# A change to a kernel

A Trainium2 kernel in raw Bass. Each change is traced through the code before it is run; then its result is given, and at the end why.

## The inputs

From the reference program:

~~~python
kernel_name = 'mk_adj_resnorm_d4_adj_r2_d7a6da'
~~~

The reference program's inputs, by name, type and shape:

~~~text
x: float32 [128, 64, 256]
adj: float32 [128, 64, 64]
nodemask: bool [128, 64]
L0_gnn_W_qkv: float32 [256, 1536]
L0_gnn_W_out: float32 [512, 256]
L0_gnn_b_out: float32 [256]
L1_gnn_W: float32 [256, 512]
L2_gnn_W1: float32 [512, 256]
L2_gnn_b1: float32 [512]
L2_gnn_gamma: float32 [512]
L2_gnn_beta: float32 [512]
L2_gnn_W2: float32 [256, 512]
L2_gnn_b2: float32 [256]
L3_gnn_Wqk: float32 [256, 256]
L3_gnn_bqk: float32 [256]
L3_gnn_Wl: float32 [256, 256]
L3_gnn_bl: float32 [256]
L3_gnn_Wr: float32 [256, 256]
L3_gnn_Wd: float32 [256, 1]
L3_gnn_bd: float32 [256]
~~~

## The kernel

This version passes the check below. Parts that the changes do not touch are left out, as marked.

~~~python
from contextlib import ExitStack
import concourse.bass as bass
from concourse import mybir
ALU = mybir.AluOpType
ACT = mybir.ActivationFunctionType
AX = mybir.AxisListType
F32 = mybir.dt.float32
F32R = mybir.dt.float32r
BF16 = mybir.dt.bfloat16
U8 = mybir.dt.uint8
P = 128
N = 64
D = 256
B = 128
H = 8
DH = 64
HID = 512
T = 4
GRP = B * N // (T * P)
TOK = T * P
C = D // P
HP = H // 2
HC = HID // P
NBIAS = HID + 3 * D
EPS_LN = 1e-5
MIX = 0.33
BIG = 2.0 ** 120
SCHEDULE = [
# ... lines 29 to 44 left out
FILLS = {"graph_a": ["ht"], "graph_b": ["cnt"], "graph_c": ["sym"], "graph_m": ["meanT"], "graph_d": ["gT"],
# ... lines 46 to 48 left out
BANK = {}
PER_BANK = [0] * 8
# ... lines 51 to 62 left out
BEFORE = {}
# ... lines 64 to 66 left out
READ_OUT = {
# ... lines 68 to 73 left out
PER = {
# ... lines 75 to 85 left out
    "spread_hi": 2, "spread_lo": 2, "relu_ready": 4, "stats_h": 4, "mv_h": 4, "var_h": 4, "rstd_h": 4, "h_ready": 4,
    "hT_hi": 4, "hT_lo": 4, "down_ready": 2,
    "sum2_ready": 2, "stats2": 4, "mv2": 4, "var2": 2, "rstd2": 2, "x3_ready": 2,
    "z_ready": 2, "gate_ready": 2, "xg_ready": 2, "turn3_hi": 2, "turn3_lo": 2, "qk_tanh": 2, "qk_hi": 2,
    "qk_lo": 2,
    "sim_ready": 1, "simsum": 1, "simeps": 1, "simrec": 1, "s_ready": 1, "sT_ready": 1, "agg3_hi": 2, "agg3_lo": 2,
    "sum3_ready": 2, "stats3": 4, "mv3": 4, "var3": 2, "rstd3": 2, "x4_ready": 2,
}
def graph_layers(nc, x, x_t, adj, adj_row0, mask_rows, wqkv, w_out, b_out, w_mean_t, w1_t, b1, gamma_c, beta_c, w2_t, b2,
                 wqk_t, bqk_c, wl_t, bl, wr_t, wd_r, bd_r, ident_c, ones3_c, mrow_c, out):
    with ExitStack() as ctx:
        def sb(name, shape, dt=F32):
            return ctx.enter_context(nc.sbuf_tensor(name, shape, dt))
        def split(name, shape):
            return [sb(name + "_hi", shape, F32R), sb(name + "_lo", shape, F32R)]
        def part(pair, *at):
            return [p[at] for p in pair]
        wq = split("wq", [P, C, H * DH])
        wk = split("wk", [P, C, H * DH])
        wv = split("wv", [P, C, H * DH])
        wo = split("wo", [P, HP, D])
        wm = split("wm", [P, 2 * C, D])
        w1 = split("w1", [P, C, HID])
        w2 = split("w2", [P, HC, D])
        wqk = split("wqk", [P, C, D])
        wlr = split("wlr", [P, 2 * C, D])
# ... lines 112 to 120 left out
        gam = sb("gam", [P, HC])
        bet = sb("bet", [P, HC])
        bqk = sb("bqk", [P, C])
# ... lines 124 to 139 left out
        prob = sb("prob", [P, T, HP, 2, N])
# ... lines 141 to 144 left out
        pT = sb("pT", [P, 2, HP, P])
# ... lines 146 to 151 left out
        meanA = sb("meanA", [P, T, P])
        meanT = sb("meanT", [P, T, P])
        hT0 = sb("hT0", [P, T, P])
        bhT = sb("bhT", [P, T, P])
        cntm = sb("cntm", [P, T])
        be = sb("be", [P, T])
# ... lines 158 to 164 left out
        hT = split("hT", [P, HC, TOK])
        x1T = part(hT, slice(None), slice(0, C))
        aggT = part(hT, slice(None), slice(C, 2 * C))
        qkT = x1T
        agg3 = aggT
        spT = split("spT", [P, C, TOK])
        xgT = spT
        r = sb("r", [P, T, HID])
        qkraw = r[:, 0:C, :]
        yw = sb("yw", [P, T, D])
        gate = r[:, C:2 * C, :].rearrange("p a (b d) -> p (a b) d", d=D)
        xg = yw
# ... lines 177 to 187 left out
        rstd = [sb(f"rstd{i}", [P, T]) for i in range(5)]
        def lent(ap, n, m):
            return ap.rearrange("p (c n) -> p c n", n=m)[:, 0:n, :]
        def flat(ap):
            return ap.rearrange("p t n -> p (t n)")
        probf = prob[:, :, :, :, :].rearrange("p t h e n -> p (t h e n)")
        raw_q, raw_k, raw_v = r[:, 0:2, :], r[:, 2:4, :], lent(flat(xl[1][:, :, :]), C, HID)
        raw_o, raw_m, raw_1 = xl[2][:, :, :], yw[:, :, :], lent(flat(xl[0][:, :, :]), C, HID)
        raw_2 = lent(probf[:, 0:HC * D], HC, D)
        raw_lr = lent(pT[:, :, :, :].rearrange("p t a n -> p (t a n)"), HC, D)
        raw_qk = lent(flat(hT0[:, :, :]), C, D)
        biasrow = probf[0:1, HC * D:HC * D + HID + 2 * D]
        trow = flat(meanT[0:1, :, :])[:, 0:D]
        rem = [flat(gmat[0:1, :, :]), flat(gT[0:1, :, :])]
        bank = [ctx.enter_context(nc.psum_tensor(f"bank{i}", [P, 512], F32)) for i in range(8)]
        SEM = {n: ctx.enter_context(nc.semaphore(n)) for n in PER}
        full = [ctx.enter_context(nc.semaphore(f"bank{i}_full")) for i in range(8)]
        weights_in = ctx.enter_context(nc.semaphore("weights_in"))
        qkv_in = ctx.enter_context(nc.semaphore("qkv_in"))
        bias_in = ctx.enter_context(nc.semaphore("bias_in"))
        t_full = ctx.enter_context(nc.semaphore("t_full"))
        t_ready = ctx.enter_context(nc.semaphore("t_ready"))
        bias_ready = ctx.enter_context(nc.semaphore("bias_ready"))
        weights_ready = ctx.enter_context(nc.semaphore("weights_ready"))
        early_in = ctx.enter_context(nc.semaphore("early_in"))
        zero_ready = ctx.enter_context(nc.semaphore("zero_ready"))
        parted = ctx.enter_context(nc.semaphore("parted"))
        setup_dve = ctx.enter_context(nc.semaphore("setup_dve"))
        def count(sem, g, k, back=0):
            n = g * PER[sem] + (k - back * PER[sem])
            return (zero_ready, 4) if isinstance(n, int) and n <= 0 else (SEM[sem], n)
        def apart(eng, g):
            if not isinstance(g, int):
                eng.sem_inc(parted, 1)
        def unit(k):
            return prob[:, k - k % 2:k - k % 2 + 2, :, k % 2, :]
        def rows_of(ap):
            return ap.rearrange("p t h n -> p (t h) n")
        def bank_of(fill, i):
            return bank[BANK[(fill, i)][0]]
        def filled(fill, i, g, back=0):
            b, c = BANK[(fill, i)]
            n = g * PER_BANK[b] + (c + 1 - back * PER_BANK[b])
            return (zero_ready, 4) if isinstance(n, int) and n <= 0 else (full[b], n)
        def emptied(fill, i, g):
            b, (f, j), back = BEFORE[(fill, i)]
            if f in ("s_even", "s_odd"):
                return count("shift_ready", g, 2 * j + 1 + (f == "s_odd"), back)
            return count(READ_OUT[f], g, j + 1, back)
        def now_full(ins, fill, i):
            ins.then_inc(full[BANK[(fill, i)][0]], 1)
# ... lines 239 to 247 left out
        def run(steps, n, a, b, c):
            group = {"N": n, "A": a, "B": b, "C": c}
            for stream, name, i in SCHEDULE:
                if group[stream] is not None and name in steps:
                    steps[name](group[stream], i)
# ... lines 253 to 260 left out
        def _(sp):
            sp.dma_start(mcst[:, :], mrow_c).then_inc(early_in, 16)
            sp.dma_start(ident[:, :], ident_c).then_inc(early_in, 16)
            sp.dma_start(onesf[:, :], ones3_c).then_inc(early_in, 16)
            wqkv_v = wqkv.rearrange("(c k) (h i d) -> i c k h d", k=P, h=H, i=3)
            def load(n, a, b):
                if n is not None:
                    sp.wait_ge(*count("xT_lo", n, 2, 1))
                    for c in range(C):
                        sp.dma_start(xTin[:, c, :], xT_g[n][:, c, :]).then_inc(SEM["xT_in"], 16)
                if a is not None:
                    sp.wait_ge(*count("mask_rows", a, 2, 1))
                    apart(sp, a)
                    sp.dma_start(masks[:, :], mask_g[a]).then_inc(SEM["mask_in"], 16)
                    sp.wait_ge(*count("mix_sum", a, 1, 1))
                    sp.dma_start(adjA[:, :, :], adj_g[a]).then_inc(SEM["adjA_in"], 16)
                    sp.wait_ge(*count("sum0_ready", a, 2, 1))
                    sp.dma_start(xin[:, :, :], x_g[a]).then_inc(SEM["x_in"], 16)
                if b is not None:
                    sp.wait_ge(*count("meanA_ready", b, 1, 1))
                    sp.wait_ge(*count("sim_ready", b, 1, 1))
                    if isinstance(b, int) and b == 0:
                        sp.wait_ge(zero_ready, 1)
                    for h in range(2):
                        sp.dma_start(adjB[h * N:(h + 1) * N, :, h * N:(h + 1) * N],
                                     adj_h[b, h]).then_inc(SEM["adjB_in"], 16)
            def store(b):
                for i in range(2):
                    sp.wait_ge(*count("x4_ready", b, i + 1))
                    sp.dma_start(out_g[b][:, 2 * i:2 * i + 2, :], xl[3][:, 2 * i:2 * i + 2, :]).then_inc(SEM["out_done"], 16)
            load(0, None, None)
            for i, w in enumerate((raw_q, raw_k, raw_v)):
                for c in range(C):
                    sp.dma_start(w[:, c, :].rearrange("p (h d) -> p h d", h=H), wqkv_v[i, c]).then_inc(qkv_in, 16)
            for dst, src in ((raw_2, w2_t), (raw_o, w_out), (raw_m, w_mean_t), (raw_1, w1_t), (raw_qk, wqk_t),
                             (raw_lr[:, 0:C, :], wl_t), (raw_lr[:, C:2 * C, :], wr_t)):
                sp.dma_start(dst, src.rearrange("(c k) n -> k c n", k=P)).then_inc(weights_in, 16)
            sp.dma_start(bqk[:, :], bqk_c).then_inc(weights_in, 16)
            sp.dma_start(row0[:, :], adj_row0).then_inc(weights_in, 16)
            load(1, 0, None)
            load(2, 1, 0)
            with sp.Fori(1, GRP - 2) as g:
                load(g + 2, g + 1, g)
                store(g - 1)
            load(None, GRP - 1, GRP - 2)
            store(GRP - 3)
            load(None, None, GRP - 1)
            store(GRP - 2)
            store(GRP - 1)
            sp.wait_ge(*count("out_done", GRP - 1, 32))
        @block.gpsimd
        def _(pool):
# ... lines 313 to 318 left out
            def bias_parts(src, lo, n):
                at = slice(lo, lo + n)
                first, second = rem[0][:, 0:n], rem[1][:, 0:n]
                before = split_steps[0]
                split_steps[0] += 6
                pool.tensor_copy(bias3[0:1, at], src).then_inc(bias_ready, 1)
                pool.wait_ge(bias_ready, before + 1)
                pool.tensor_tensor(first, src, bias3[0:1, at], ALU.subtract).then_inc(bias_ready, 1)
                pool.wait_ge(bias_ready, before + 2)
                pool.tensor_copy(bias3[32:33, at], first).then_inc(bias_ready, 1)
                pool.wait_ge(bias_ready, before + 3)
                pool.tensor_copy(second, bias3[32:33, at]).then_inc(bias_ready, 1)
                pool.wait_ge(bias_ready, before + 4)
                pool.tensor_tensor(second, first, second, ALU.subtract).then_inc(bias_ready, 1)
                pool.wait_ge(bias_ready, before + 5)
                pool.tensor_copy(bias3[64:65, at], second).then_inc(bias_ready, 1)
                pool.wait_ge(bias_ready, before + 6)
            pool.wait_ge(bias_in, 16 * 8)
            bias_parts(biasrow[:, 0:HID], 0, HID)
            bias_parts(biasrow[:, HID:HID + 2 * D], HID, 2 * D)
            def keys(g, i):
                if isinstance(g, int) and g == 0 and i == 1:
                    pool.wait_ge(t_ready, 1)
                    bias_parts(trow, HID + 2 * D, D)
            def residual(g, i):
                pool.wait_ge(*count("x_in", g, 16))
                pool.tensor_tensor(xin[:, :, :], xin[:, :, :],
                                   bout[:, :].rearrange("p (a d) -> p a d", a=1).broadcast_to([P, T, D]),
                                   ALU.add).then_inc(SEM["xb_ready"], 1)
            def inv_root(g, layer, name, lo, hi, k):
                pool.wait_ge(*count(f"mv{name}", g, hi))
                n = "_h" if layer == 4 else str(layer)
                apart(pool, g)
                pool.tensor_scalar(var[layer][:, lo:hi], mv[layer][:, lo:hi, 1], EPS_LN, None,
                                   ALU.add).then_inc(SEM[f"var{n}"], 1)
                pool.wait_ge(*count(f"var{n}", g, k + 1))
                pool.tensor_tensor(rstd[layer][:, lo:hi], var[layer][:, lo:hi], negh[:, lo:hi],
                                   ALU.pow).then_inc(SEM[f"rstd{n}"], 1)
            def graph_a(g, i):
                pool.wait_ge(*count("rdeg_ready", g, 1))
                pool.wait_ge(*count("adjB_in", g, 32))
                pool.wait_ge(*filled("meanT", 0, g, 1))
                pool.tensor_tensor(meanA[:, :, :], adjB[:, :, :],
                                   rdeg[:, :].rearrange("p (t a) -> p t a", a=1).broadcast_to([P, T, P]),
                                   ALU.mult).then_inc(SEM["meanA_ready"], 1)
            def graph_b(g, i):
                pool.wait_ge(*count("be_ready", g, 1))
                pool.wait_ge(*count("ht_ready", g, 1))
                pool.tensor_tensor(bhT[:, :, :], hT0[:, :, :],
                                   be[:, :].rearrange("p (t a) -> p t a", a=1).broadcast_to([P, T, P]),
                                   ALU.mult).then_inc(SEM["bht_ready"], 1)
            def gate_argument(g, i):
                pool.wait_ge(*filled("turn_h", HC - 1, g))
                pool.tensor_tensor(gate[:, :, :], wd[:, :].rearrange("p (a d) -> p a d", a=1).broadcast_to([P, T, D]),
                                   deg[:, :].rearrange("p (t a) -> p t a", a=1).broadcast_to([P, T, D]),
                                   ALU.mult).then_inc(SEM["z_ready"], 1)
                pool.wait_ge(*count("z_ready", g, 1))
                pool.tensor_tensor(gate[:, :, :], gate[:, :, :],
                                   bd[:, :].rearrange("p (a d) -> p a d", a=1).broadcast_to([P, T, D]),
                                   ALU.add).then_inc(SEM["z_ready"], 1)
            def split_low(g, i):
                for c in range(C):
                    pool.wait_ge(*count("xT_hi", g, c + 1))
                    pool.tensor_tensor(xT[1][:, c, :], xTin[:, c, :], xT[0][:, c, :].bitcast(F32),
                                       ALU.subtract).then_inc(SEM["xT_lo"], 1)
            steps = {
                "mask": residual, "k": keys, "graph_a": graph_a, "graph_b": graph_b, "gate": gate_argument, "split_low": split_low,
                "out0": lambda g, i: inv_root(g, 0, "0", 2 * i, 2 * i + 2, i),
                "mean": lambda g, i: inv_root(g, 1, "1", 2 * i, 2 * i + 2, i),
                "hyper": lambda g, i: inv_root(g, 2, "2", 2 * i, 2 * i + 2, i),
# ... lines 389 to 393 left out
        def _(act):
            def row(ap, n=P):
                return ap.rearrange("(a n) -> a n", a=1).broadcast_to([n, ap.shape[0]])
            act.dma_start(gam[:, :], gamma_c).then_inc(bias_in, 16)
            act.dma_start(bet[:, :], beta_c).then_inc(bias_in, 16)
            act.dma_start(biasrow[:, 0:HID], row(b1, 1)).then_inc(bias_in, 16)
            act.dma_start(biasrow[:, HID:HID + D], row(b2, 1)).then_inc(bias_in, 16)
            act.dma_start(biasrow[:, HID + D:HID + 2 * D], row(bl, 1)).then_inc(bias_in, 16)
            act.dma_start(bout[:, :], row(b_out)).then_inc(bias_in, 16)
            act.dma_start(wd[:, :], row(wd_r)).then_inc(bias_in, 16)
            act.dma_start(bd[:, :], row(bd_r)).then_inc(bias_in, 16)
            def split(g, i):
                for c in range(C):
                    act.wait_ge(*count("xT_in", g, 32))
                    act.wait_ge(*filled("v", T - 1, g, 1))
                    act.activation(xT[0][:, c, :], xTin[:, c, :], ACT.Copy).then_inc(SEM["xT_hi"], 1)
            def copy_out(g, fill, i, dst, ready, func=ACT.Copy, **kw):
                act.wait_ge(*filled(fill, i, g))
                src = bank_of(fill, i)
                act.activation(dst, src[:, :], func, **kw).then_inc(SEM[ready], 1)
            def mixmat(g, i):
                act.wait_ge(*count("adjA_in", g, 16))
                act.activation(expA[:, :, :], adjA[:, :, :], ACT.Exp, scale=-1.0).then_inc(SEM["expA_ready"], 1)
            def val(g, i):
                act.wait_ge(*filled("v", i, g))
                src = bank_of("v", i)[:, :].rearrange("n (p e d) -> n e p d", e=2, d=DH)
                for gr in range(2):
                    for e in range(2):
                        ins = act.activation(v[e * N:(e + 1) * N, i, gr, :, :], src[gr * N:(gr + 1) * N, e], ACT.Copy)
                ins.then_inc(SEM["v_ready"], 1)
            def shift(g, k):
                act.wait_ge(*count("shift_ready", g, k + 1))
                act.activation(rows_of(unit(k)), rows_of(unit(k)), ACT.Exp,
                               scale=float(DH) ** -0.5).then_inc(SEM["exp_ready"], 1)
            def pv(g, i):
                act.wait_ge(*filled("oT", i, g))
                src = bank_of("oT", i)
                ins = act.activation(oT[0][:, :, (i % 2) * P:(i % 2 + 1) * P],
                                     src[:, :].rearrange("p (a n) -> p a n", a=HP), ACT.Copy)
                ins.then_inc(SEM["oT_hi"], 1)
            def graph_a(g, i):
                act.wait_ge(*filled("ht", 0, g))
                src = bank_of("ht", 0)
                ins = act.activation(flat(hT0[:, :, :]), src[:, 0:T * P // 2].bitcast(BF16), ACT.Copy)
                ins.then_inc(SEM["ht_ready"], 1)
            def up(g, i):
                copy_out(g, "up", i, r[:, i, :], "relu_ready", ACT.Relu)
            def down(g, i):
                copy_out(g, "down", i, flat(yw[:, 2 * i:2 * i + 2, :]), "down_ready")
            def hyper(g, i):
                act.wait_ge(*count("z_ready", g, 2))
                act.activation(gate[:, 2 * i:2 * i + 2, :], gate[:, 2 * i:2 * i + 2, :], ACT.Tanh,
                               scale=0.5).then_inc(SEM["gate_ready"], 1)
            def qk(g, i):
                copy_out(g, "qk", i, qkraw[:, i, :], "qk_tanh", ACT.Tanh, scale=0.25, bias=bqk[:, i:i + 1])
            steps = {
                "split": split, "mixmat": mixmat, "v": val, "shift": shift, "pv": pv, "graph_a": graph_a, "up": up,
                "down": down, "hyper": hyper, "qk": qk,
# ... lines 452 to 466 left out
        def _(dve):
            done = [0]
            def setup(ins):
                done[0] += 1
                ins.then_inc(setup_dve, 1)
                dve.wait_ge(setup_dve, done[0])
# ... lines 473 to 475 left out
            done[0] = 2
            def split_weight(pair, src):
                setup(dve.tensor_copy(pair[0][:, :, :], src))
                dve.tensor_tensor(pair[1][:, :, :], src, pair[0][:, :, :].bitcast(F32),
                                  ALU.subtract).then_inc(weights_ready, 1)
            dve.wait_ge(qkv_in, 16 * 3 * C)
            split_weight(wq, raw_q)
            split_weight(wk, raw_k)
            split_weight(wv, raw_v)
            def other_weights():
                dve.wait_ge(weights_in, 16 * 9)
                dve.wait_ge(bias_in, 16 * 8)
                dve.wait_ge(t_full, 1)
                dve.tensor_copy(trow, bank[7][0:1, 0:D]).then_inc(t_ready, 1)
                for c in range(HC):
                    ins = dve.tensor_scalar(raw_2[:, c, :], raw_2[:, c, :], gam[:, c:c + 1], None, ALU.mult)
                setup(ins)
                setup(dve.tensor_scalar(raw_lr, raw_lr, 0.5, None, ALU.mult))
                setup(dve.tensor_scalar(bqk[:, :], bqk[:, :], 0.5, None, ALU.mult))
                for pair, src in ((wo, raw_o), (wm, raw_m), (w1, raw_1), (w2, raw_2), (wqk, raw_qk), (wlr, raw_lr)):
                    split_weight(pair, src)
            def wide(ap, n):
                return ap.rearrange("p (t a) -> p t a", a=1).broadcast_to([ap.shape[0], ap.shape[1], n])
            def low_part(g, fill, i, lo, hi, name):
                dve.wait_ge(*count(f"{name}_hi", g, i + 1))
                src = bank_of(fill, i)[:, :]
                if len(lo.shape) == 3:
                    src = src.rearrange("p (a n) -> p a n", a=lo.shape[1])
                dve.tensor_tensor(lo, src, hi.bitcast(F32), ALU.subtract).then_inc(SEM[f"{name}_lo"], 1)
            def low_chunk(pair, fill, name):
                return lambda g, i: low_part(g, fill, i, pair[1][:, i, :], pair[0][:, i, :], name)
            def pv(g, i):
                at = slice((i % 2) * P, (i % 2 + 1) * P)
                low_part(g, "oT", i, oT[1][:, :, at], oT[0][:, :, at], "oT")
            def keys(g, i):
                if isinstance(g, int) and g == 0 and i == 1:
                    other_weights()
            def norm(g, layer, src, lo, hi):
                n = "_h" if layer == 4 else str(layer)
                for t in range(lo, hi):
                    dve.bn_stats(stats[layer][:, t, :], src[:, t, :]).then_inc(SEM[f"stats{n}"], 1)
                for t in range(lo, hi):
                    dve.wait_ge(*count(f"stats{n}", g, t + 1))
                    apart(dve, g)
                    dve.bn_aggr(mv[layer][:, t, :], stats[layer][:, t, :]).then_inc(SEM[f"mv{n}"], 1)
            def scale(g, layer, x, lo, hi, ready, k):
                n = "_h" if layer == 4 else str(layer)
                dve.wait_ge(*count(f"rstd{n}", g, k + 1))
                for t in range(lo, hi):
                    ins = dve.tensor_scalar(x[:, t, :], x[:, t, :], mv[layer][:, t, 0:1],
                                            rstd[layer][:, t:t + 1], ALU.subtract, ALU.mult)
                ins.then_inc(SEM[ready], 1)
# ... lines 528 to 571 left out
            def out0(g, i):
                lo, hi = 2 * i, 2 * i + 2
                dve.wait_ge(*filled("out0", i, g))
                src = bank_of("out0", i)
                dve.wait_ge(*count("xb_ready", g, 1))
                ins = dve.tensor_tensor(flat(xl[0][:, lo:hi, :]), src[:, :], flat(xin[:, lo:hi, :]), ALU.add)
                ins.then_inc(SEM["sum0_ready"], 1)
                dve.wait_ge(*count("sum0_ready", g, i + 1))
                norm(g, 0, xl[0], lo, hi)
# ... lines 581 to 611 left out
            def mean(g, i):
                lo, hi = 2 * i, 2 * i + 2
                dve.wait_ge(*filled("mean", i, g))
                src = bank_of("mean", i)
                dve.wait_ge(*count("x1_ready", g, 2))
                dve.wait_ge(*count("out_done", g, 32, 1))
                ins = dve.scalar_tensor_tensor(out=flat(xl[1][:, lo:hi, :]), in0=src[:, :], scalar=0.0,
                                               in1=flat(xl[0][:, lo:hi, :]), op0=ALU.max, op1=ALU.add)
                ins.then_inc(SEM["sum1_ready"], 1)
                dve.wait_ge(*count("sum1_ready", g, i + 1))
                norm(g, 1, xl[1], lo, hi)
            def up(g, i):
                dve.wait_ge(*count("relu_ready", g, i + 1))
                norm(g, 4, r, i, i + 1)
                if i > 0:
                    scale(g, 4, r, i - 1, i, "h_ready", i - 1)
                if i == T - 1:
                    scale(g, 4, r, i, i + 1, "h_ready", i)
            def qk(g, i):
                dve.wait_ge(*count("qk_tanh", g, i + 1))
                dve.tensor_scalar(qkT[0][:, i, :], qkraw[:, i, :], 1.0, None, ALU.add).then_inc(SEM["qk_hi"], 1)
                dve.wait_ge(*count("qk_hi", g, i + 1))
                dve.scalar_tensor_tensor(out=qkT[1][:, i, :], in0=qkraw[:, i, :], scalar=1.0,
                                         in1=qkT[0][:, i, :].bitcast(F32), op0=ALU.add,
                                         op1=ALU.subtract).then_inc(SEM["qk_lo"], 1)
            def hyper(g, i):
                lo, hi = 2 * i, 2 * i + 2
                dve.wait_ge(*filled("hyper", i, g))
                src = bank_of("hyper", i)
                dve.wait_ge(*count("x2_ready", g, 2))
                ins = dve.scalar_tensor_tensor(out=flat(xl[2][:, lo:hi, :]), in0=flat(xl[1][:, lo:hi, :]), scalar=2.0,
                                               in1=src[:, :], op0=ALU.mult, op1=ALU.add)
                ins.then_inc(SEM["sum2_ready"], 1)
                dve.wait_ge(*count("sum2_ready", g, i + 1))
                norm(g, 2, xl[2], lo, hi)
# ... lines 647 to 654 left out
            def simi(g, i):
                dve.wait_ge(*filled("sim", 0, g))
                src = bank_of("sim", 0)
                dve.wait_ge(*count("adjB_in", g, 32))
                ins = dve.tensor_tensor(flat(sim[:, :, :]), src[:, :], flat(adjB[:, :, :]), ALU.mult)
                ins.then_inc(SEM["sim_ready"], 1)
                dve.wait_ge(*count("sim_ready", g, 1))
                dve.tensor_reduce(simsum[:, :], sim[:, :, :], AX.X, ALU.add).then_inc(SEM["simsum"], 1)
                dve.wait_ge(*count("simsum", g, 1))
                dve.tensor_scalar(simeps[:, :], simsum[:, :], 64e-6, None, ALU.add).then_inc(SEM["simeps"], 1)
                dve.wait_ge(*count("simeps", g, 1))
                dve.reciprocal(simrec[:, :], simeps[:, :]).then_inc(SEM["simrec"], 1)
                dve.wait_ge(*count("simrec", g, 1))
                dve.tensor_tensor(smat[:, :, :], sim[:, :, :], wide(simrec[:, :], P), ALU.mult).then_inc(SEM["s_ready"], 1)
            def out3(g, i):
                lo, hi = 2 * i, 2 * i + 2
# ... lines 671 to 675 left out
                dve.wait_ge(*count("sum3_ready", g, i + 1))
                norm(g, 3, xl[3], lo, hi)
            steps = {
                "mask": mask, "mixmat": mixmat, "k": keys, "shift": shift, "soft": soft, "pv": pv, "out0": out0,
                "graph_a": graph_a, "graph_b": graph_b, "graph_c": graph_c, "mean": mean, "up": up, "hyper": hyper,
                "qk": qk, "sim": simi, "out3": out3, "gated": gated,
                "scale0": lambda g, i: scale(g, 0, xl[0], 2 * i, 2 * i + 2, "x1_ready", i),
# ... lines 683 to 689 left out
        @block.tensor
        def _(pe):
            pe.wait_ge(setup_dve, 2)
            pe.wait_ge(weights_in, 16 * 9)
            pe.wait_ge(bias_in, 16 * 8)
            for c in range(HC):
                ins = pe.matmul(bank[7][0:1, 0:D], bet[:, c:c + 1], raw_2[:, c, :], start=(c == 0), stop=(c == HC - 1))
            ins.then_inc(t_full, 1)
            pe.wait_ge(weights_ready, 3)
            def product(out_ap, pairs, bias=None):
                if bias is not None:
                    pe.matmul(out_ap, ones3[0:96, :], bias3[:, bias[0]:bias[1]], start=True, stop=False)
                for j, (l, rr) in enumerate(pairs):
                    pe.matmul(out_ap, l[0], rr[0], start=(bias is None and j == 0), stop=False)
                    pe.matmul(out_ap, l[0], rr[1], start=False, stop=False)
                    ins = pe.matmul(out_ap, l[1], rr[0], start=False, stop=(j == len(pairs) - 1))
                return ins
            def tile_of(pair, c, t):
                return [x[:, c, t * P:(t + 1) * P] for x in pair]
            def chunk(pair, c, cols=slice(None)):
                return [x[:, c, cols] for x in pair]
            def mixmat(g, i):
                pe.wait_ge(*count("mask_rows", g, 2))
                pe.wait_ge(*emptied("mixmat", 0, g))
                dst = bank_of("mixmat", 0)
                apart(pe, g)
                for t in range(T):
                    ins = pe.matmul(dst[:, t * N:(t + 1) * N], mi[:, t, :], mj[:, t, :],
                                    start=True, stop=True)
                now_full(ins, "mixmat", 0)
            def proj(name, w, g, i):
                pe.wait_ge(*count("xT_lo", g, 2))
                pe.wait_ge(*emptied(name, i, g))
                dst = bank_of(name, i)
                now_full(product(dst[:, :], [(chunk(w, c, slice(i * P, (i + 1) * P)), chunk(xT, c)) for c in range(C)]), name, i)
            def val(g, i):
                pe.wait_ge(*emptied("v", i, g))
                dst = bank_of("v", i)
                now_full(product(dst[:, :], [(tile_of(xT, c, i), chunk(wv, c)) for c in range(C)]), "v", i)
            def score(g, i):
                if isinstance(g, int) and g == 0 and i == 0:
                    pe.wait_ge(weights_ready, 9)
                    pe.wait_ge(bias_ready, 18)
                pe.wait_ge(*count("q_ready", g, HP))
                pe.wait_ge(*count("k_ready", g, HP))
                pe.wait_ge(*emptied("s_odd", i, g))
                dst = [bank_of("s_even", i), bank_of("s_odd", i)]
                apart(pe, g)
                for e in range(2):
                    for k in range(2):
                        pe.matmul(dst[e][:, k * HP * N:(k + 1) * HP * N], mi[:, 2 * i + k, :],
                                  mj[:, 2 * i + k:2 * i + k + 1, :].broadcast_to([4, HP, N]),
                                  start=(k == 0), stop=False, skip_group_check=True)
                ins = None
                for k in range(2):
                    for p in range(HP):
                        for gr in range(2):
                            for e in range(2):
                                tok = slice((2 * i + k) * P + gr * N, (2 * i + k) * P + (gr + 1) * N)
                                col = (k * HP + p) * N
                                ins0, ins = ins, pe.matmul(dst[e][gr * N:(gr + 1) * N, col:col + N],
                                                qT[e * DH:(e + 1) * DH, p, tok], kT[e * DH:(e + 1) * DH, p, tok],
                                                start=False, stop=(k == 1 and p == HP - 1), skip_group_check=True)
                now_full(ins0, "s_even", i)
                now_full(ins, "s_odd", i)
# ... lines 755 to 762 left out
            def pv(g, i):
                pe.wait_ge(*count("pT_ready", g, i + 1))
                pe.wait_ge(*count("v_ready", g, i + 1))
                pe.wait_ge(*emptied("oT", i, g))
                dst = bank_of("oT", i)
                apart(pe, g)
                for p in range(HP):
                    for gr in range(2):
                        for e in range(2):
                            rows = slice(e * N, (e + 1) * N)
                            ins = pe.matmul(dst[rows, p * P + gr * N:p * P + (gr + 1) * N], v[rows, i, gr, p, :],
                                            pT[rows, i % 2, p, gr * N:(gr + 1) * N], start=True, stop=True,
                                            skip_group_check=True)
                now_full(ins, "oT", i)
            def two_tiles(name, i, pairs_of, bias=None):
                dst = bank_of(name, i)
                for k in range(2):
                    ins = product(dst[:, k * D:(k + 1) * D], pairs_of(2 * i + k), bias)
                now_full(ins, name, i)
            def out0(g, i):
                pe.wait_ge(*count("oT_lo", g, 2 * i + 2))
                pe.wait_ge(*emptied("out0", i, g))
                two_tiles("out0", i, lambda t: [(tile_of(oT, p, t % 2), chunk(wo, p)) for p in range(HP)])
            def turned(name, g, i, src, ready, n):
# ... lines 787 to 791 left out
                now_full(ins, name, i)
            def graph_a(g, i):
                pe.wait_ge(*count("edge_ready", g, 1))
                pe.wait_ge(*emptied("ht", 0, g))
# ... lines 796 to 830 left out
            def gathered(name, g, i, src, mat):
                pe.wait_ge(*emptied(name, i, g))
                dst = bank_of(name, i)
                for t in range(T):
                    ins = pe.matmul(dst[:, t * P:(t + 1) * P], src[:, t, i * P:(i + 1) * P], mat[:, t, :],
                                    start=True, stop=True)
                now_full(ins, name, i)
            def agg(g, i):
                pe.wait_ge(*count("meanT_ready", g, 1))
                gathered("agg", g, i, xl[0], meanT)
            def mean(g, i):
                pe.wait_ge(*count("turn1_lo", g, 2))
                pe.wait_ge(*count("agg_lo", g, 2))
                two_tiles("mean", i, lambda t: [(tile_of(x1T, c, t), chunk(wm, c)) for c in range(C)]
                          + [(tile_of(aggT, c, t), chunk(wm, C + c)) for c in range(C)])
            def spread(g, i):
                pe.wait_ge(*count("x2_ready", g, 2))
                pe.wait_ge(*count("gT_ready", g, 1))
                gathered("spread", g, i, xl[1], gT)
            def up(g, i):
                pe.wait_ge(*count("spread_lo", g, 2))
                pe.wait_ge(*emptied("up", i, g))
                dst = bank_of("up", i)
                now_full(product(dst[:, :], [(tile_of(spT, c, i), chunk(w1, c)) for c in range(C)], (0, HID)), "up", i)
            def down(g, i):
                pe.wait_ge(*count("hT_lo", g, HC))
                pe.wait_ge(*emptied("down", i, g))
                two_tiles("down", i, lambda t: [(tile_of(hT, c, t), chunk(w2, c)) for c in range(HC)],
                          (HID + 2 * D, NBIAS))
            def hyper(g, i):
                pe.wait_ge(*count("down_ready", g, i + 1))
                pe.wait_ge(*emptied("hyper", i, g))
                dst = bank_of("hyper", i)
                for k in range(2):
                    half = dst[:, k * D:(k + 1) * D]
                    pe.matmul(half, ones3[0:96, :], bias3[:, HID:HID + D], start=True, stop=False)
                    ins = pe.matmul(half, gT[:, 2 * i + k, :], yw[:, 2 * i + k, :], start=False, stop=True)
                now_full(ins, "hyper", i)
            def qk(g, i):
                pe.wait_ge(*count("turn3_lo", g, 2))
                pe.wait_ge(*emptied("qk", i, g))
                dst = bank_of("qk", i)
                now_full(product(dst[:, :], [(chunk(wqk, c, slice(i * P, (i + 1) * P)), chunk(xgT, c)) for c in range(C)]), "qk", i)
            def simi(g, i):
                pe.wait_ge(*count("qk_lo", g, 2))
                pe.wait_ge(*emptied("sim", 0, g))
                dst = bank_of("sim", 0)
                for t in range(T):
                    ins = product(dst[:, t * P:(t + 1) * P], [(tile_of(qkT, c, t), tile_of(qkT, c, t)) for c in range(C)])
                now_full(ins, "sim", 0)
            def turn_s(g, i):
                pe.wait_ge(*count("s_ready", g, 1))
                pe.wait_ge(*emptied("turn_s", 0, g))
                dst = bank_of("turn_s", 0)
                for t in range(T):
                    ins = pe.transpose(dst[:, t * P:(t + 1) * P], smat[:, t, :], ident[:, :])
                now_full(ins, "turn_s", 0)
            def agg3_(g, i):
                pe.wait_ge(*count("sT_ready", g, 1))
                gathered("agg3", g, i, xg, sT)
            def out3(g, i):
                pe.wait_ge(*count("agg3_lo", g, 2))
                pe.wait_ge(*emptied("out3", i, g))
                two_tiles("out3", i, lambda t: [(tile_of(agg3, c, t), chunk(wlr, c)) for c in range(C)]
                          + [(tile_of(xgT, c, t), chunk(wlr, C + c)) for c in range(C)], (HID + D, HID + 2 * D))
# ... lines 896 to 907 left out
def kernel(**inputs):
# ... lines 909 to 936 left out
    for name, arr in arrays.items():
        arr = _np.ascontiguousarray(arr)
        maps[f"in_{name}"] = arr
        args.append(nc.dram_tensor(f"in_{name}", arr.shape, _mybir.dt.from_np(arr.dtype), kind="ExternalInput").ap())
    out = nc.dram_tensor("out_x", (B, N, D), F32, kind="ExternalOutput").ap()
# ... lines 942 to 945 left out
~~~

## The check

Each version is built for the chip and then run in the instruction-level simulator with its race detector on. The run must end, and the outputs must be finite and agree with the reference within bounds. A version can fail by a data race, a semaphore race, a deadlock, NaN or inf, wrong values, a read of memory that it has not written, or a refusal by the build. The simulator fills memory that was never written with NaN and refuses most reads of bytes that still belong to an earlier tile.

## Change 1, to the kernel above

~~~diff
--- before.py
+++ after.py
@@ -86,8 +86,7 @@
     "spread_hi": 2, "spread_lo": 2, "relu_ready": 4, "stats_h": 4, "mv_h": 4, "var_h": 4, "rstd_h": 4, "h_ready": 4,
     "hT_hi": 4, "hT_lo": 4, "down_ready": 2,
     "sum2_ready": 2, "stats2": 4, "mv2": 4, "var2": 2, "rstd2": 2, "x3_ready": 2,
-    "z_ready": 2, "gate_ready": 2, "xg_ready": 2, "turn3_hi": 2, "turn3_lo": 2, "qk_tanh": 2, "qk_hi": 2,
-    "qk_lo": 2,
+    "z_ready": 2, "gate_ready": 2, "xg_ready": 2, "turn3_hi": 2, "turn3_lo": 2, "qk_tanh": 2, "qk_ready": 2,
     "sim_ready": 1, "simsum": 1, "simeps": 1, "simrec": 1, "s_ready": 1, "sT_ready": 1, "agg3_hi": 2, "agg3_lo": 2,
     "sum3_ready": 2, "stats3": 4, "mv3": 4, "var3": 2, "rstd3": 2, "x4_ready": 2,
 }
@@ -165,12 +164,11 @@
         hT = split("hT", [P, HC, TOK])
         x1T = part(hT, slice(None), slice(0, C))
         aggT = part(hT, slice(None), slice(C, 2 * C))
-        qkT = x1T
         agg3 = aggT
         spT = split("spT", [P, C, TOK])
         xgT = spT
         r = sb("r", [P, T, HID])
-        qkraw = r[:, 0:C, :]
+        qkT = r[:, 0:C, :]
         yw = sb("yw", [P, T, D])
         gate = r[:, C:2 * C, :].rearrange("p a (b d) -> p (a b) d", d=D)
         xg = yw
@@ -190,13 +188,11 @@
             return ap.rearrange("p (c n) -> p c n", n=m)[:, 0:n, :]
         def flat(ap):
             return ap.rearrange("p t n -> p (t n)")
-        probf = prob[:, :, :, :, :].rearrange("p t h e n -> p (t h e n)")
         raw_q, raw_k, raw_v = r[:, 0:2, :], r[:, 2:4, :], lent(flat(xl[1][:, :, :]), C, HID)
         raw_o, raw_m, raw_1 = xl[2][:, :, :], yw[:, :, :], lent(flat(xl[0][:, :, :]), C, HID)
-        raw_2 = lent(probf[:, 0:HC * D], HC, D)
-        raw_lr = lent(pT[:, :, :, :].rearrange("p t a n -> p (t a n)"), HC, D)
+        raw_2, raw_lr = lent(flat(raw_q), HC, D), lent(flat(raw_k), HC, D)
         raw_qk = lent(flat(hT0[:, :, :]), C, D)
-        biasrow = probf[0:1, HC * D:HC * D + HID + 2 * D]
+        b1row, b2row = flat(bhT[0:1, :, :]), flat(meanA[0:1, :, :])
         trow = flat(meanT[0:1, :, :])[:, 0:D]
         rem = [flat(gmat[0:1, :, :]), flat(gT[0:1, :, :])]
         bank = [ctx.enter_context(nc.psum_tensor(f"bank{i}", [P, 512], F32)) for i in range(8)]
@@ -289,12 +285,20 @@
                     sp.wait_ge(*count("x4_ready", b, i + 1))
                     sp.dma_start(out_g[b][:, 2 * i:2 * i + 2, :], xl[3][:, 2 * i:2 * i + 2, :]).then_inc(SEM["out_done"], 16)
             load(0, None, None)
+            def matrix(dst, src):
+                sp.dma_start(dst, src.rearrange("(c k) n -> k c n", k=P)).then_inc(weights_in, 16)
             for i, w in enumerate((raw_q, raw_k, raw_v)):
                 for c in range(C):
                     sp.dma_start(w[:, c, :].rearrange("p (h d) -> p h d", h=H), wqkv_v[i, c]).then_inc(qkv_in, 16)
-            for dst, src in ((raw_2, w2_t), (raw_o, w_out), (raw_m, w_mean_t), (raw_1, w1_t), (raw_qk, wqk_t),
-                             (raw_lr[:, 0:C, :], wl_t), (raw_lr[:, C:2 * C, :], wr_t)):
-                sp.dma_start(dst, src.rearrange("(c k) n -> k c n", k=P)).then_inc(weights_in, 16)
+            matrix(raw_o, w_out)
+            matrix(raw_1, w1_t)
+            sp.wait_ge(weights_ready, 1)
+            matrix(raw_2, w2_t)
+            matrix(raw_m, w_mean_t)
+            matrix(raw_qk, wqk_t)
+            sp.wait_ge(weights_ready, 2)
+            matrix(raw_lr[:, 0:C, :], wl_t)
+            matrix(raw_lr[:, C:2 * C, :], wr_t)
             sp.dma_start(bqk[:, :], bqk_c).then_inc(weights_in, 16)
             sp.dma_start(row0[:, :], adj_row0).then_inc(weights_in, 16)
             load(1, 0, None)
@@ -333,11 +337,12 @@
                 pool.wait_ge(bias_ready, before + 5)
                 pool.tensor_copy(bias3[64:65, at], second).then_inc(bias_ready, 1)
                 pool.wait_ge(bias_ready, before + 6)
-            pool.wait_ge(bias_in, 16 * 8)
-            bias_parts(biasrow[:, 0:HID], 0, HID)
-            bias_parts(biasrow[:, HID:HID + 2 * D], HID, 2 * D)
-            def keys(g, i):
-                if isinstance(g, int) and g == 0 and i == 1:
+            def biases(g, i):
+                if isinstance(g, int) and g == 0 and i == 0:
+                    pool.wait_ge(bias_in, 16 * 8)
+                    bias_parts(b1row, 0, HID)
+                    bias_parts(b2row, HID, 2 * D)
+                if isinstance(g, int) and g == 0 and i == 3:
                     pool.wait_ge(t_ready, 1)
                     bias_parts(trow, HID + 2 * D, D)
             def residual(g, i):
@@ -382,7 +387,7 @@
                     pool.tensor_tensor(xT[1][:, c, :], xTin[:, c, :], xT[0][:, c, :].bitcast(F32),
                                        ALU.subtract).then_inc(SEM["xT_lo"], 1)
             steps = {
-                "mask": residual, "k": keys, "graph_a": graph_a, "graph_b": graph_b, "gate": gate_argument, "split_low": split_low,
+                "mask": residual, "pv": biases, "graph_a": graph_a, "graph_b": graph_b, "gate": gate_argument, "split_low": split_low,
                 "out0": lambda g, i: inv_root(g, 0, "0", 2 * i, 2 * i + 2, i),
                 "mean": lambda g, i: inv_root(g, 1, "1", 2 * i, 2 * i + 2, i),
                 "hyper": lambda g, i: inv_root(g, 2, "2", 2 * i, 2 * i + 2, i),
@@ -396,9 +401,9 @@
                 return ap.rearrange("(a n) -> a n", a=1).broadcast_to([n, ap.shape[0]])
             act.dma_start(gam[:, :], gamma_c).then_inc(bias_in, 16)
             act.dma_start(bet[:, :], beta_c).then_inc(bias_in, 16)
-            act.dma_start(biasrow[:, 0:HID], row(b1, 1)).then_inc(bias_in, 16)
-            act.dma_start(biasrow[:, HID:HID + D], row(b2, 1)).then_inc(bias_in, 16)
-            act.dma_start(biasrow[:, HID + D:HID + 2 * D], row(bl, 1)).then_inc(bias_in, 16)
+            act.dma_start(b1row, row(b1, 1)).then_inc(bias_in, 16)
+            act.dma_start(b2row[:, 0:D], row(b2, 1)).then_inc(bias_in, 16)
+            act.dma_start(b2row[:, D:2 * D], row(bl, 1)).then_inc(bias_in, 16)
             act.dma_start(bout[:, :], row(b_out)).then_inc(bias_in, 16)
             act.dma_start(wd[:, :], row(wd_r)).then_inc(bias_in, 16)
             act.dma_start(bd[:, :], row(bd_r)).then_inc(bias_in, 16)
@@ -445,7 +450,7 @@
                 act.activation(gate[:, 2 * i:2 * i + 2, :], gate[:, 2 * i:2 * i + 2, :], ACT.Tanh,
                                scale=0.5).then_inc(SEM["gate_ready"], 1)
             def qk(g, i):
-                copy_out(g, "qk", i, qkraw[:, i, :], "qk_tanh", ACT.Tanh, scale=0.25, bias=bqk[:, i:i + 1])
+                copy_out(g, "qk", i, qkT[:, i, :], "qk_tanh", ACT.Tanh, scale=0.25, bias=bqk[:, i:i + 1])
             steps = {
                 "split": split, "mixmat": mixmat, "v": val, "shift": shift, "pv": pv, "graph_a": graph_a, "up": up,
                 "down": down, "hyper": hyper, "qk": qk,
@@ -478,22 +483,9 @@
                 setup(dve.tensor_copy(pair[0][:, :, :], src))
                 dve.tensor_tensor(pair[1][:, :, :], src, pair[0][:, :, :].bitcast(F32),
                                   ALU.subtract).then_inc(weights_ready, 1)
-            dve.wait_ge(qkv_in, 16 * 3 * C)
-            split_weight(wq, raw_q)
-            split_weight(wk, raw_k)
-            split_weight(wv, raw_v)
-            def other_weights():
-                dve.wait_ge(weights_in, 16 * 9)
-                dve.wait_ge(bias_in, 16 * 8)
-                dve.wait_ge(t_full, 1)
-                dve.tensor_copy(trow, bank[7][0:1, 0:D]).then_inc(t_ready, 1)
-                for c in range(HC):
-                    ins = dve.tensor_scalar(raw_2[:, c, :], raw_2[:, c, :], gam[:, c:c + 1], None, ALU.mult)
-                setup(ins)
-                setup(dve.tensor_scalar(raw_lr, raw_lr, 0.5, None, ALU.mult))
-                setup(dve.tensor_scalar(bqk[:, :], bqk[:, :], 0.5, None, ALU.mult))
-                for pair, src in ((wo, raw_o), (wm, raw_m), (w1, raw_1), (w2, raw_2), (wqk, raw_qk), (wlr, raw_lr)):
-                    split_weight(pair, src)
+            for k, (pair, src) in enumerate(((wq, raw_q), (wk, raw_k), (wv, raw_v))):
+                dve.wait_ge(qkv_in, 16 * C * (k + 1))
+                split_weight(pair, src)
             def wide(ap, n):
                 return ap.rearrange("p (t a) -> p t a", a=1).broadcast_to([ap.shape[0], ap.shape[1], n])
             def low_part(g, fill, i, lo, hi, name):
@@ -504,12 +496,31 @@
                 dve.tensor_tensor(lo, src, hi.bitcast(F32), ALU.subtract).then_inc(SEM[f"{name}_lo"], 1)
             def low_chunk(pair, fill, name):
                 return lambda g, i: low_part(g, fill, i, pair[1][:, i, :], pair[0][:, i, :], name)
+            def other_weights(i):
+                if i == 0:
+                    dve.wait_ge(weights_in, 16 * 9)
+                    split_weight(wo, raw_o)
+                    split_weight(w1, raw_1)
+                if i == 1:
+                    split_weight(wm, raw_m)
+                    split_weight(wqk, raw_qk)
+                if i == 2:
+                    setup(dve.tensor_scalar(raw_lr, raw_lr, 0.5, None, ALU.mult))
+                    setup(dve.tensor_scalar(bqk[:, :], bqk[:, :], 0.5, None, ALU.mult))
+                    split_weight(wlr, raw_lr)
+                if i == 3:
+                    dve.wait_ge(bias_in, 16 * 8)
+                    dve.wait_ge(t_full, 1)
+                    dve.tensor_copy(trow, bank[7][0:1, 0:D]).then_inc(t_ready, 1)
+                    for c in range(HC):
+                        ins = dve.tensor_scalar(raw_2[:, c, :], raw_2[:, c, :], gam[:, c:c + 1], None, ALU.mult)
+                    setup(ins)
+                    split_weight(w2, raw_2)
             def pv(g, i):
+                if isinstance(g, int) and g == 0:
+                    other_weights(i)
                 at = slice((i % 2) * P, (i % 2 + 1) * P)
                 low_part(g, "oT", i, oT[1][:, :, at], oT[0][:, :, at], "oT")
-            def keys(g, i):
-                if isinstance(g, int) and g == 0 and i == 1:
-                    other_weights()
             def norm(g, layer, src, lo, hi):
                 n = "_h" if layer == 4 else str(layer)
                 for t in range(lo, hi):
@@ -629,11 +640,7 @@
                     scale(g, 4, r, i, i + 1, "h_ready", i)
             def qk(g, i):
                 dve.wait_ge(*count("qk_tanh", g, i + 1))
-                dve.tensor_scalar(qkT[0][:, i, :], qkraw[:, i, :], 1.0, None, ALU.add).then_inc(SEM["qk_hi"], 1)
-                dve.wait_ge(*count("qk_hi", g, i + 1))
-                dve.scalar_tensor_tensor(out=qkT[1][:, i, :], in0=qkraw[:, i, :], scalar=1.0,
-                                         in1=qkT[0][:, i, :].bitcast(F32), op0=ALU.add,
-                                         op1=ALU.subtract).then_inc(SEM["qk_lo"], 1)
+                dve.tensor_scalar(qkT[:, i, :], qkT[:, i, :], 1.0, None, ALU.add).then_inc(SEM["qk_ready"], 1)
             def hyper(g, i):
                 lo, hi = 2 * i, 2 * i + 2
                 dve.wait_ge(*filled("hyper", i, g))
@@ -676,7 +683,7 @@
                 dve.wait_ge(*count("sum3_ready", g, i + 1))
                 norm(g, 3, xl[3], lo, hi)
             steps = {
-                "mask": mask, "mixmat": mixmat, "k": keys, "shift": shift, "soft": soft, "pv": pv, "out0": out0,
+                "mask": mask, "mixmat": mixmat, "shift": shift, "soft": soft, "pv": pv, "out0": out0,
                 "graph_a": graph_a, "graph_b": graph_b, "graph_c": graph_c, "mean": mean, "up": up, "hyper": hyper,
                 "qk": qk, "sim": simi, "out3": out3, "gated": gated,
                 "scale0": lambda g, i: scale(g, 0, xl[0], 2 * i, 2 * i + 2, "x1_ready", i),
@@ -690,12 +697,6 @@
         @block.tensor
         def _(pe):
             pe.wait_ge(setup_dve, 2)
-            pe.wait_ge(weights_in, 16 * 9)
-            pe.wait_ge(bias_in, 16 * 8)
-            for c in range(HC):
-                ins = pe.matmul(bank[7][0:1, 0:D], bet[:, c:c + 1], raw_2[:, c, :], start=(c == 0), stop=(c == HC - 1))
-            ins.then_inc(t_full, 1)
-            pe.wait_ge(weights_ready, 3)
             def product(out_ap, pairs, bias=None):
                 if bias is not None:
                     pe.matmul(out_ap, ones3[0:96, :], bias3[:, bias[0]:bias[1]], start=True, stop=False)
@@ -717,19 +718,27 @@
                     ins = pe.matmul(dst[:, t * N:(t + 1) * N], mi[:, t, :], mj[:, t, :],
                                     start=True, stop=True)
                 now_full(ins, "mixmat", 0)
+            def beta_row():
+                pe.wait_ge(weights_in, 16 * 9)
+                pe.wait_ge(bias_in, 16 * 8)
+                for c in range(HC):
+                    ins = pe.matmul(bank[7][0:1, 0:D], bet[:, c:c + 1], raw_2[:, c, :], start=(c == 0),
+                                    stop=(c == HC - 1))
+                ins.then_inc(t_full, 1)
             def proj(name, w, g, i):
+                if isinstance(g, int) and g == 0 and i == 0:
+                    pe.wait_ge(weights_ready, 1 if name == "q" else 2)
                 pe.wait_ge(*count("xT_lo", g, 2))
                 pe.wait_ge(*emptied(name, i, g))
                 dst = bank_of(name, i)
                 now_full(product(dst[:, :], [(chunk(w, c, slice(i * P, (i + 1) * P)), chunk(xT, c)) for c in range(C)]), name, i)
             def val(g, i):
+                if isinstance(g, int) and g == 0 and i == 0:
+                    pe.wait_ge(weights_ready, 3)
                 pe.wait_ge(*emptied("v", i, g))
                 dst = bank_of("v", i)
                 now_full(product(dst[:, :], [(tile_of(xT, c, i), chunk(wv, c)) for c in range(C)]), "v", i)
             def score(g, i):
-                if isinstance(g, int) and g == 0 and i == 0:
-                    pe.wait_ge(weights_ready, 9)
-                    pe.wait_ge(bias_ready, 18)
                 pe.wait_ge(*count("q_ready", g, HP))
                 pe.wait_ge(*count("k_ready", g, HP))
                 pe.wait_ge(*emptied("s_odd", i, g))
@@ -780,6 +789,9 @@
                     ins = product(dst[:, k * D:(k + 1) * D], pairs_of(2 * i + k), bias)
                 now_full(ins, name, i)
             def out0(g, i):
+                if isinstance(g, int) and g == 0 and i == 0:
+                    beta_row()
+                    pe.wait_ge(weights_ready, 4)
                 pe.wait_ge(*count("oT_lo", g, 2 * i + 2))
                 pe.wait_ge(*emptied("out0", i, g))
                 two_tiles("out0", i, lambda t: [(tile_of(oT, p, t % 2), chunk(wo, p)) for p in range(HP)])
@@ -839,6 +851,9 @@
                 pe.wait_ge(*count("meanT_ready", g, 1))
                 gathered("agg", g, i, xl[0], meanT)
             def mean(g, i):
+                if isinstance(g, int) and g == 0 and i == 0:
+                    pe.wait_ge(weights_ready, 9)
+                    pe.wait_ge(bias_ready, 18)
                 pe.wait_ge(*count("turn1_lo", g, 2))
                 pe.wait_ge(*count("agg_lo", g, 2))
                 two_tiles("mean", i, lambda t: [(tile_of(x1T, c, t), chunk(wm, c)) for c in range(C)]
@@ -872,11 +887,13 @@
                 dst = bank_of("qk", i)
                 now_full(product(dst[:, :], [(chunk(wqk, c, slice(i * P, (i + 1) * P)), chunk(xgT, c)) for c in range(C)]), "qk", i)
             def simi(g, i):
-                pe.wait_ge(*count("qk_lo", g, 2))
+                pe.wait_ge(*count("qk_ready", g, 2))
                 pe.wait_ge(*emptied("sim", 0, g))
                 dst = bank_of("sim", 0)
                 for t in range(T):
-                    ins = product(dst[:, t * P:(t + 1) * P], [(tile_of(qkT, c, t), tile_of(qkT, c, t)) for c in range(C)])
+                    for c in range(C):
+                        tile = qkT[:, c, t * P:(t + 1) * P]
+                        ins = pe.matmul(dst[:, t * P:(t + 1) * P], tile, tile, start=(c == 0), stop=(c == C - 1))
                 now_full(ins, "sim", 0)
             def turn_s(g, i):
                 pe.wait_ge(*count("s_ready", g, 1))
~~~

### Trace

1. Diff in order.
 - `PER`: `qk_hi`, `qk_lo` leave; `qk_ready` (2) enters.
 - `qkT` becomes the F32 view `r[:, 0:C, :]`, replacing the split pair over `hT`.
 - Staging: `raw_2` and `raw_lr` move onto `raw_q` and `raw_k` (inside `r`). `b1row` lies in `bhT`, `b2row` in `meanA`.
 - SP: loads reordered, with waits on `weights_ready` 1 and 2.
 - Pool: the wait `bias_in` 128 and two `bias_parts` calls move from the block head into step "pv", i=0. The `trow` part moves to pv i=3.
 - ACT: row DMAs target the new rows; `qk` writes the new `qkT`.
 - DVE: `qkv_in` waits become 32, 64, 96. Other splits spread over pv 0..3. `qk` is one add.
 - PE: head waits and the beta product move to `beta_row()` in out0; `weights_ready` waits are placed at first use; `simi` uses plain F32 matmuls.

2. Staging shapes. `raw_q` is [128, 2, 512], so `flat` gives 1024 and `lent(…, HC, D)` needs 4*256 = 1024. `raw_lr` is the same on `raw_k`. `b1row` is flat `bhT[0:1]`, 4*128 = 512 = HID. `b2row` holds 512 = 2*D. All fit.

3. Does `w2_t` overwrite `raw_q` too early? SP has `sp.wait_ge(weights_ready, 1)` before `matrix(raw_2, w2_t)`. That increment sits on the DVE subtract, the last reader of `raw_q`, and the preceding copy is waited by `setup`. For `raw_lr`, value 2 means the `raw_k` subtract is done. The DVE splits depend on `qkv_in`, whose six DMAs are issued earlier, so SP cannot block here.

4. Count of `weights_in`: raw_o, raw_1, raw_2, raw_m, raw_qk, two halves of raw_lr, bqk, row0 = 9, matching `16 * 9`. `weights_ready` order: wq 1, wk 2, wv 3, wo 4, w1 5, wm 6, wqk 7, wlr 8, w2 9. PE waits 1 or 2 in `proj`, 3 in `val`, 4 in `out0`, 9 in `mean`. Each matches its operand. `bias_ready` reaches 6, 12, 18.

5. Can the new placement cycle? DVE pv 3 waits `t_full`, set by PE at out0 i=0. That out0 needs `oT_lo` 2, from DVE pv 0 and 1; its `beta_row` needs only DMAs. Pool pv 3 needs `t_ready`, from DVE pv 3. Since `oT` holds two tiles, out0 i=0 naturally precedes pv 2's reuse. The exact `SCHEDULE` is left out, but the printed dependencies form no cycle.

6. `beta_row` writes `bank[7][0:1, 0:D]` during attention, with no `emptied` wait, and DVE reads it at pv 3. Does another fill own bank 7 then? The `BANK` construction is omitted, so this stays open.

7. `qkv_in`: DVE waits 32 for `raw_q`, while six SP DMAs all add 16 to the same semaphore. Are those 32 necessarily from the first two? The Trainium skill's DMA page says completion is not FIFO per issuing engine, and that with several DMAs in flight on one semaphore an intermediate count can pass before the earlier one landed. Early portions of the `raw_k` DMAs can fill the count. The old single wait `16 * 3 * C` was the full total and immune. The new waits at 32 and 64 are exposed on the chip; only 96 is sound. This is a real hazard. Whether the detector honours it depends on how it orders DMAs of one queue.

8. Pool wait removed from the head: `pool.wait_ge(bias_in, 16 * 8)`. What did it cover besides the rows? `bout` is written by `act.dma_start(bout[:, :], row(b_out)).then_inc(bias_in, 16)`. Its reader on Pool is `residual`, mapped to step "mask":
 `pool.wait_ge(*count("x_in", g, 16))`, then `tensor_tensor(xin, xin, bout…, ALU.add)`.
 For g = 0 this waits `x_in` ≥ 16 only. The new `bias_in` wait is in `biases`, mapped to "pv", i=0. Masks feed the scores, scores the softmax, and softmax feeds `pv`; thus mask work for group 0 belongs before its pv work.

9. Is `bout` ordered some other way? `x_in` is incremented by an SP DMA. Before it SP waits `weights_ready` 1 and 2 (from `qkv_in`), then initial-state counts; none follows `bias_in`. Pool's `split_low` waits `xT_hi` from ACT; ACT issued the bias DMAs earlier, but issue is not completion, and `split` waits only `xT_in` and the bank. DVE waits `bias_in` at pv 3, PE in `out0`; both later. Lines 313 to 318 of Pool's head are omitted, but they were followed by the explicit removed wait. No printed edge orders the `bout` DMA write before the Pool read. This is an unordered write and read of the same SBUF bytes.

10. Other readers of bias data. `wd`, `bd` in `gate_argument` follow `turn_h`, after PE `mean` and `weights_ready` 9, which follows DVE's `bias_in` wait. `bqk` is scaled at pv 2 and read by ACT `qk` after the PE chain. `gam` is read after `bias_in` at pv 3. These close. The readers of `row0` are left out.

11. `qkT` in `r`: ACT tanh writes it, DVE adds in place after `qk_tanh`, PE waits `qk_ready` 2. `gate` is the other half, `C:2C`, hence disjoint. The next group's `up` writes `r` after later PE work, and `sim` readout follows the matmuls. Plain F32 operands with start on c=0 and stop on c=1 are legal, and 128 columns fit the bank.

12. Weighing. The `bout` read lacks any order on every schedule that puts mask before pv, so the race detector should report a data race, even if the simulated DMA usually lands in time. The partial `qkv_in` waits come even earlier and could be reported as a semaphore race, if DMAs of one queue are not treated as ordered. Bank 7 is a further possible conflict. The forecast is a failure by a data race, with a semaphore race as second choice.

Verdict before the run: it fails with a data race (chance of passing: 13 in 100).

### Result

The version failed with a semaphore race.

~~~text
SemaphoreRace: DVE (I-1187) waits for semaphore $206 qkv_in >= 32, which can be met by SP (I-58) (incremented it to 16), SP (I-59) (incremented it to 32) and also by SP (I-62) (incremented it to 80), SP (I-63) (incremented it to 96): on hardware the wait may pass after either.
~~~

## Trying a fix

Step 7 found it: the DVE wait `qkv_in >= 32` counts I-58 and I-59, yet I-62 and I-63, unordered with it, raise the same semaphore. Each weight needs its own semaphore, which keeps early splitting. The same lost full-total protection exposes `bout` (steps 8 and 9); `residual` gets its wait.

~~~diff
--- before.py
+++ after.py
@@ -200,5 +200,5 @@
         full = [ctx.enter_context(nc.semaphore(f"bank{i}_full")) for i in range(8)]
         weights_in = ctx.enter_context(nc.semaphore("weights_in"))
-        qkv_in = ctx.enter_context(nc.semaphore("qkv_in"))
+        qkv_in = [ctx.enter_context(nc.semaphore(f"qkv_in{i}")) for i in range(3)]
         bias_in = ctx.enter_context(nc.semaphore("bias_in"))
         t_full = ctx.enter_context(nc.semaphore("t_full"))
@@ -290,5 +290,5 @@
             for i, w in enumerate((raw_q, raw_k, raw_v)):
                 for c in range(C):
-                    sp.dma_start(w[:, c, :].rearrange("p (h d) -> p h d", h=H), wqkv_v[i, c]).then_inc(qkv_in, 16)
+                    sp.dma_start(w[:, c, :].rearrange("p (h d) -> p h d", h=H), wqkv_v[i, c]).then_inc(qkv_in[i], 16)
             matrix(raw_o, w_out)
             matrix(raw_1, w1_t)
@@ -347,4 +347,6 @@
                     bias_parts(trow, HID + 2 * D, D)
             def residual(g, i):
+                if isinstance(g, int) and g == 0:
+                    pool.wait_ge(bias_in, 16 * 8)
                 pool.wait_ge(*count("x_in", g, 16))
                 pool.tensor_tensor(xin[:, :, :], xin[:, :, :],
@@ -485,5 +487,5 @@
                                   ALU.subtract).then_inc(weights_ready, 1)
             for k, (pair, src) in enumerate(((wq, raw_q), (wk, raw_k), (wv, raw_v))):
-                dve.wait_ge(qkv_in, 16 * C * (k + 1))
+                dve.wait_ge(qkv_in[k], 16 * C)
                 split_weight(pair, src)
             def wide(ap, n):
~~~

Each of the three semaphores receives exactly two increments of 16, and its wait asks for all 32, so no other DMA can satisfy it. The `bias_in` wait orders the `bout` load before its Pool reader and depends only on ACT's unconditional DMAs. Two more semaphores should fit. The remaining risks rest on left-out lines: the owner of bank 7 when `beta_row` writes it, and the readers of `row0`. Chance of passing: 66 in 100.

The patched version passed the check.

The run confirms that the patched version passes the simulator; it was not run on a chip. The three semaphores cure the `qkv_in` fault and give up none of the early splitting. The `bout` hunk was not tested alone, so it is not proven. "The same lost full-total protection" is inexact: `pool.wait_ge(bias_in, 16 * 8)` kept its total and moved to `biases`. "Each weight needs its own semaphore" is too strict: one semaphore would also do if the later loads were ordered after the earlier wait or after the increments it counts. `beta_row` still writes bank 7 without an `emptied` wait.

## Why change 1 failed

The rule that decides the case is that a wait for at least a count names particular DMAs only when the other increments of that semaphore are ordered after the wait or after the increments it counts. The Trainium skill's DMA page gives the reason: completion is not in issue order, and each transfer's engines count separately, so part-finished DMAs can fill a partial count too.

Before the change these lines were protected by one wait for the full total, `16 * 3 * C`. On a chip the skill reports stale partitions in a measured case of in-flight DMAs sharing one semaphore; wrong `wq` or `wk` on this kernel is not run.

The trace in hindsight. Step 7 had the cause and saw that only 96 is sound. The error is in step 12, which put it second behind `bout` on the doubt "if DMAs of one queue are not treated as ordered". Step 7's own rule had already answered that for the chip. The order also favours `qkv_in`: `residual` waits for `x_in`, whose first DMA SP issues only after `sp.wait_ge(weights_ready, 2)`, and that count follows the DVE waits for 32 and 64.

Steps 8 and 9 name a second fault, the `bout` read. It is likely real, but no run shows it, because the first run stopped at `qkv_in` and the patched version orders the read.

Step 9 is wrong that only "initial-state counts" follow the `weights_ready` waits: in `load(1, 0, None)` the wait `count("xT_lo", n, 2, 1)` with n = 1 asks for `xT_lo` >= 2, which group 0's `split_low` supplies. Its conclusion stands, since no wait printed in `split_low` or in ACT's `split` is on `bias_in`.

Step 11 closed the reuse of `r` with "after later PE work" and quoted no line. Step 6 left bank 7 open; the unguarded write stays in the patched version, which passed the simulator.

To carry over. When one wait for the full total of several DMAs is cut into waits for partial totals on the same semaphore, check whether other DMAs in flight could supply each partial count. If so, give each part its own semaphore, or order the other increments after the wait or after the increments it counts.
